# A change to a kernel

A Trainium2 kernel in raw Bass. Each change is traced through the code before it is run; then its result is given, and at the end why.

## The inputs

From the reference program:

~~~python
kernel_name = 'mk_adj_preln_d4_adj_r2_51e902'
~~~

The reference program's inputs, by name, type and shape:

~~~text
x: float32 [32, 256, 256]
adj: int32 [256, 256]
L0_gnn_W: float32 [256, 256]
L0_gnn_a_src: float32 [256]
L0_gnn_a_dst: float32 [256]
L1_gnn_W_heads: float32 [4, 256, 256]
L1_gnn_a_heads: float32 [4, 512]
L1_gnn_W_out: float32 [1024, 256]
L1_gnn_a_out: float32 [512]
L1_gnn_w1: float32 [256, 256]
L1_gnn_b1: float32 [256]
L1_gnn_w2: float32 [256, 256]
L1_gnn_b2: float32 [256]
L1_gnn_ln_gamma: float32 [256]
L1_gnn_ln_beta: float32 [256]
L2_gnn_W: float32 [256, 512]
L2_gnn_b: float32 [256]
L3_gnn_Wq: float32 [256, 256]
L3_gnn_bq: float32 [256]
L3_gnn_Wk: float32 [256, 256]
L3_gnn_bk: float32 [256]
L3_gnn_Wv: float32 [256, 256]
L3_gnn_bv: float32 [256]
L3_gnn_Wo: float32 [256, 256]
L3_gnn_bo: float32 [256]
~~~

## The kernel

This version passes the check below. Parts that the changes do not touch are left out, as marked.

~~~python
from contextlib import ExitStack
import concourse.bass as bass
from concourse import mybir
f32 = mybir.dt.float32
f32r = mybir.dt.float32r
i32 = mybir.dt.int32
ALU = mybir.AluOpType
ACT = mybir.ActivationFunctionType
AX = mybir.AxisListType
P = 128
NB, N, D = 32, 256, 256
T = N // P
K = D // P
H1 = 4
H3 = 8
DH = D // H3
SLOTS = 4
ITERS = NB // SLOTS
EPS = 1e-5
MASKED = -1e30
SLOPE = [0.2] + [0.01] * (H1 + 1)
GATS = 2 + H1
ROUNDS = GATS + H3
SCALE = float(DH) ** -0.5
LN0, LN1, LNF, LN2, LN3 = range(5)
NLN = 5
TURN = {LN0: 0, LN1: 1, LN2: 2, LN3: 3}
def slot_steps():
    def norm(n):
        out = [("stats", n), ("coef", n), ("norm", n)]
        return out + ([("turn", n), ("hi", n), ("lo", n)] if n in TURN else [])
    def soften(g):
        return [("dst", g), ("dmax", g), ("leak", g), ("logit", g), ("prob", g)]
    def mix(g):
        return [("pturn", g), ("pvals", g), ("mix", g)]
    def elu(e):
        return [("expo", e), ("elu", e), ("eturn", e), ("eT", e)]
    first = norm(LN0) + [("proj", 0), ("vals", 0), ("sd", 0)] + soften(0) + mix(0) + [("x0", 0)]
    first += norm(LN1)
    for p in range(1, 5):
        first += [("proj", p), ("vals", p)]
    first += [("sdp", 0), ("sd", 1)]
    first += soften(1)
    for h in range(H1):
        if h + 1 < H1:
            a, b = soften(h + 2), mix(h + 1) + elu(h)
            first += [a[0], a[1], b[0], a[2], b[1], a[3], b[2], a[4], *b[3:]]
        else:
            first += mix(h + 1) + elu(h)
    second = [("proj", 5), ("vals", 5), ("sd", 2)] + soften(5) + mix(5) + elu(H1)
    second += [("up", 0), ("relu", 0), ("down", 0), ("ysum", 0)] + norm(LNF) + [("gain", 0), ("x1", 0)]
    second += norm(LN2) + [("msg", 0), ("mhi", 0), ("mlo", 0), ("self", 0), ("nbr", 0), ("x2", 0)]
    second += norm(LN3) + [("q", 0), ("k", 0), ("qs", 0), ("ks", 0), ("v", 0), ("vs", 0)]
    second += [("score", 0), ("smax", 0), ("sprob", 0)]
    for h in range(H3):
        a = [("score", h + 1), ("smax", h + 1), ("sprob", h + 1)] if h + 1 < H3 else []
        b = [("spturn", h), ("spvals", h), ("smix", h), ("onorm", h)]
        second += [x for pair in zip(a + [None], b) for x in pair if x] if a else b
    second += [("oturn", 0), ("oT", 0), ("wo", 0), ("done", 0)]
    return first, second
def merge(lists):
    at = [(( i + 0.5) / len(one), n, i) for n, one in enumerate(lists) for i in range(len(one))]
    return [lists[n][i] for _, n, i in sorted(at)]
def build(nc, x, adj, W0, a0s, a0d, W1, a1, WO1, aO1, w1, b1, w2, b2, gam, bet, W2, b2g,
          Wq, bq, Wk, bk, Wv, bv, Wo, bo, out):
    with ExitStack() as ctx:
        def sb(name, shape, dt=f32):
            return ctx.enter_context(nc.sbuf_tensor(name, [P, *shape], dt))
        def sem(name):
            return ctx.enter_context(nc.semaphore(name))
        def per_slot(name, shape, dt=f32):
            return [sb(f"{name}{s}", shape, dt) for s in range(SLOTS)]
        def sems(name):
            return [sem(f"{name}{s}") for s in range(SLOTS)]
        ident = sb("ident", [P])
        w0h, w0l = sb("w0h", [K, D + 2], f32r), sb("w0l", [K, D + 2], f32r)
        w1h, w1l = sb("w1h", [K, H1 * D], f32r), sb("w1l", [K, H1 * D], f32r)
        a1h, a1l = sb("a1h", [K, 2 * H1], f32r), sb("a1l", [K, 2 * H1], f32r)
# ... lines 79 to 95 left out
        X = per_slot("X", [T, D])
        HN = per_slot("HN", [T, D])
        HH, HL = per_slot("HH", [K, N], f32r), per_slot("HL", [K, N], f32r)
        ST, MV = per_slot("ST", [T, 6]), per_slot("MV", [T, 2])
        VE, NM, RS, NMR = (per_slot(n, [T]) for n in ("VE", "NM", "RS", "NMR"))
        VAL = per_slot("VAL", [T, H1 * D])
        SD = per_slot("SD", [T, 2 * H1])
        NAS = per_slot("NAS", [T, H1])
        SMX = [per_slot(f"SMX{j}_", [T]) for j in range(2)]
        NDM, U, NMX = per_slot("NDM", [T]), per_slot("U", [T]), per_slot("NMX", [T])
        LG = per_slot("LG", [T, N])
        LK = per_slot("LK", [T, N])
        PR = per_slot("PR", [T, N])
        PT = per_slot("PT", [T, N])
        SUM = [per_slot(f"SUM{j}_", [T]) for j in range(2)]
        RI = [per_slot(f"RI{j}_", [T]) for j in range(2)]
        EL = per_slot("EL", [T, D])
        ET = per_slot("ET", [H1 * K, N])
        EX, F1, Y = HN, PT, LK
        MH, ML = HH, HL
        XB = EL
        OT = [v[:, 0:K, :] for v in ET]
        XO = [v[:, K:2 * K, :] for v in ET]
        SG = [LG, LK]
        QT = [v[:, :, 0:N] for v in VAL]
        KT = [v[:, :, N:2 * N] for v in VAL]
        VV = [v[:, :, 2 * N:3 * N] for v in VAL]
        O3 = [v[:, :, 3 * N:4 * N] for v in VAL]
        def banks(name):
            return [ctx.enter_context(nc.psum_tensor(f"{name}{s}", [P, 512], f32)) for s in range(SLOTS)]
        bankA, bankB = banks("bankA"), banks("bankB")
        AB = [[bankA[s], bankB[s]] for s in range(SLOTS)]
        def s_bank(s, h):
            return AB[s][1 - h % 2]
        def t_bank(s, h):
            return AB[s][1 - h % 2]
        HN_BANK = {LN0: 0, LN1: 1, LN2: 0, LN3: 1}
        def dst_bank(s, g):
            return AB[s][1 if g == 1 else 0]
        def m_bank(s, h):
            return AB[s][h % 2]
        def two(ap):
            return ap[:, :].rearrange("p (t n) -> p t n", t=2)
        w_in = [sem(f"w_in{j}") for j in range(4)]
        set_dve, set_pool, set_pe = sem("set_dve"), sem("set_pool"), sem("set_pe")
        reducing = sem("reducing")
        x_in, stored = sems("x_in"), sems("stored")
        stats, coef_up, normed = sems("stats"), sems("coef_up"), sems("normed")
        turned, hi_up, lo_up = sems("turned"), sems("hi_up"), sems("lo_up")
        dst_up, dmax_up, leak_up, logit_up = (sems(n) for n in ("dst_up", "dmax_up", "leak_up", "logit_up"))
        prob_up, pturned, pvals_up, mixed = sems("prob_up"), sems("pturned"), sems("pvals_up"), sems("mixed")
        rinv_up, score_up, smax_up, o_up = sems("rinv_up"), sems("score_up"), sems("smax_up"), sems("o_up")
        expo_up, elu_up, eturned, eT_up = sems("expo_up"), sems("elu_up"), sems("eturned"), sems("eT_up")
        xb_up, side_up, done = sems("xb_up"), sems("side_up"), sems("done")
        product = sems("product")
        moved = sems("moved")
        taken = sems("taken")
        PROJ0, PROJ1, PARTS, PROJ5, UP, DOWN, MSG, NBR, Q, KEY, V, WO = 1, 2, 6, 7, 8, 9, 10, 11, 12, 13, 14, 15
        PRODUCTS = 15
        M_VAL0, M_VAL1, M_VAL5, M_RELU, M_MSG, M_Q, M_V, M_O, MOVES = 1, 2, 6, 7, 8, 9, 10, 11, 11
        T_SD0, T_SD1, T_SD5, T_MSG, T_OWN, T_KEY, TAKES = 1, 2, 3, 4, 5, 6, 6
        first, second = slot_steps()
        GA, GB = list(range(SLOTS // 2)), list(range(SLOTS // 2, SLOTS))
        def tag(steps, group, late):
            return [[(name, s, late, arg) for name, arg in steps] for s in group]
        def walk(eng, handlers):
            def run(steps, it):
                for name, s, late, arg in steps:
                    if name in handlers:
                        handlers[name](s, it + late if late else it, arg)
            run(merge(tag(first, GA, 0)), 0)
            with eng.Fori(0, ITERS - 1) as it:
                run(merge(tag(second, GA, 0) + tag(first, GB, 0)), it)
                run(merge(tag(first, GA, 1) + tag(second, GB, 0)), it)
            run(merge(tag(second, GA, 0) + tag(first, GB, 0)), ITERS - 1)
            run(merge(tag(second, GB, 0)), ITERS - 1)
        def wait(eng, s_, it, per_pass, n):
            eng.wait_ge(s_, it * per_pass + n)
        raw = {n: ET[0][:, 2 * j:2 * j + 2, :] for j, n in enumerate(("Wq", "Wk", "Wv", "Wo"))}
        raw2 = VAL[0][:, 0:2, 0:2 * D]
        raw0 = VAL[0][:, :, 2 * D:3 * D]
        raw1 = VAL[1][:, :, :]
        adji = PR[0][:, :, :].bitcast(i32)
        adjf = PR[1]
        av = ET[1]
        junk = LK[0]
        brow = LK[1][:, 0, 0:P]
        a0b = EL[0]
        aOb = EL[1]
        WA, WA1 = sb("WA", [K, 2]), sb("WA1", [K, 2 * H1])
        whole = slice(0, D)
        TURNS = [(adjT, None, whole), (wqh, wql, whole), (wkh, wkl, whole), (wvh, wvl, whole),
                 (w2h, w2l, slice(0, D)), (w2h, w2l, slice(D, 2 * D)), (woT, None, whole)]
        TURN_SRC = [adjf[:, :, :], raw["Wq"], raw["Wk"], raw["Wv"], raw2[:, :, 0:D], raw2[:, :, D:2 * D], raw["Wo"]]
        TURN_MARKS = [17, 19, 21, 23, 25, 27, 28]
        SET_ALL = 29
        turn_marks = []
        w_counts = []
        with nc.Block() as block:
            @block.sync
            def _(sp):
                def bc(v):
                    return v.partition_broadcast(P)
                g0 = [(adji, adj.rearrange("(t p) n -> p t n", p=P)),
                      (wup[:, :, :], w1.rearrange("(t p) n -> p t n", p=P)),
                      (wdown[:, :, :], w2.rearrange("(t p) n -> p t n", p=P)),
                      (wout[:, :, 0:D], WO1.rearrange("(t p) n -> p t n", p=P))]
                g1 = [(raw0, W0.rearrange("(t p) n -> p t n", p=P)),
                      (a0b[:, 0, :], bc(a0s)), (a0b[:, 1, :], bc(a0d)),
                      (aOb[:, 0, :], bc(aO1[0:D])), (aOb[:, 1, :], bc(aO1[D:2 * D]))]
                g1 += [(raw1[:, :, h * D:(h + 1) * D], W1[h].rearrange("(t p) n -> p t n", p=P)) for h in range(H1)]
                g1 += [(av[:, 2 * h + j, :], bc(a1[h, j * D:(j + 1) * D])) for h in range(H1) for j in range(2)]
                g2 = [(raw[n], w.rearrange("(t p) n -> p t n", p=P))
                      for n, w in (("Wq", Wq), ("Wk", Wk), ("Wv", Wv), ("Wo", Wo))]
                g2 += [(raw2, W2.rearrange("(t p) n -> p t n", p=P))]
                g3 = [(degb[:, 0, :], bc(b2g)), (degb[:, 1, :], bc(b2g)), (ffnb[:, :], bc(b2)),
                      (gamb[:, :], bc(gam)), (betb[:, :], bc(bet)), (bob[:, :], bc(bo))]
                g3 += [(brow[2 * j:2 * j + 2, :], v.rearrange("(t p) -> t p", p=P)) for j, v in enumerate((b1, bq, bk, bv))]
                for j, g in enumerate((g0, g1, g2, g3)):
                    for dst, src in g:
                        sp.dma_start(dst, src).then_inc(w_in[j], 16)
                w_counts.extend(16 * len(g) for g in (g0, g1, g2, g3))
                def rows(dram, it, s):
                    return dram[bass.ds(it * SLOTS + s, 1), :, :].rearrange("a (t p) d -> p (a t) d", p=P)
                for s in range(SLOTS):
                    sp.dma_start(X[s][:, :, :], rows(x, 0, s)).then_inc(x_in[s], 16)
                with sp.Fori(0, ITERS - 1) as it:
                    for s in range(SLOTS):
                        wait(sp, xb_up[s], it, 3, 3)
                        wait(sp, normed[s], it, NLN, NLN)
                        sp.dma_start(X[s][:, :, :], rows(x, it + 1, s)).then_inc(x_in[s], 16)
                        wait(sp, done[s], it, 1, 1)
                        sp.dma_start(rows(out, it, s), XO[s]).then_inc(stored[s], 16)
                for s in range(SLOTS):
                    wait(sp, done[s], ITERS - 1, 1, 1)
                    sp.dma_start(rows(out, ITERS - 1, s), XO[s]).then_inc(stored[s], 16)
                for s in range(SLOTS):
                    sp.wait_ge(stored[s], 16 * ITERS + 1)
            @block.gpsimd
            def _(pool):
                pool.memset(ident[:, :], 0.0).then_inc(set_pool, 1)
                pool.memset(minus_half[:, :], -0.5).then_inc(set_pool, 1)
                pool.memset(zero[:, :], 0.0).then_inc(set_pool, 1)
                pool.wait_ge(set_pool, 3)
                pool.affine_select(out=ident[:, :], in_=ident[:, :], compare_op=ALU.not_equal, fill=1.0,
                                   base=0, pattern=[[-1, P]], channel_multiplier=1).then_inc(set_pool, 1)
                pool.wait_ge(set_dve, SET_ALL)
                def coef(s, it, n):
                    wait(pool, stats[s], it, NLN, n + 1)
                    pool.tensor_tensor(NM[s][:, :], zero[:, :], MV[s][:, :, 0], ALU.subtract)
                    pool.tensor_scalar(VE[s][:, :], MV[s][:, :, 1], EPS, 1.0, ALU.add, ALU.mult)
                    pool.drain()
                    pool.tensor_tensor(RS[s][:, :], VE[s][:, :], minus_half[:, :], ALU.pow)
                    pool.drain()
                    pool.tensor_tensor(NMR[s][:, :], NM[s][:, :], RS[s][:, :], ALU.mult).then_inc(coef_up[s], 1)
                    if n == LN2:
                        add_bias(s, it, 1)
                    if n == LN3:
                        add_bias(s, it, 2)
                def add_bias(s, it, j):
                    for t in range(T):
                        b = (betb[:, :], degb[:, t, :], bob[:, :])[j]
                        ins = pool.tensor_tensor(XB[s][:, t, :], X[s][:, t, :], b, ALU.add)
                    ins.then_inc(xb_up[s], 1)
                def gb(s, it, _):
                    wait(pool, eturned[s], it, H1 + 1, H1 + 1)
                    for t in range(T):
                        ins = pool.tensor_tensor(EL[s][:, t, :], EL[s][:, t, :], ffnb[:, :], ALU.add)
                    ins.then_inc(side_up[s], 1)
                def gain(s, it, _):
                    wait(pool, normed[s], it, NLN, LNF + 1)
                    for t in range(T):
                        ins = pool.tensor_tensor(Y[s][:, t, :], HN[s][:, t, :], gamb[:, :], ALU.mult)
                    ins.then_inc(side_up[s], 1)
                    add_bias(s, it, 0)
                walk(pool, {"coef": coef, "up": gb, "gain": gain})
            @block.scalar
            def _(act):
                act.wait_ge(set_dve, SET_ALL)
                def norm(s, it, n):
                    wait(act, coef_up[s], it, NLN, n + 1)
                    f = ACT.Identity if n == LNF else ACT.Relu
                    src = Y if n == LNF else X
                    for t in range(T):
                        ins = act.activation(HN[s][:, t, :], src[s][:, t, :], f, bias=NMR[s][:, t:t + 1],
                                             scale=RS[s][:, t:t + 1])
                    ins.then_inc(normed[s], 1)
                def hi(s, it, n):
                    wait(act, turned[s], it, 5, TURN[n] + 1)
                    act.activation(HH[s][:, :, :], two(AB[s][HN_BANK[n]]), ACT.Copy).then_inc(hi_up[s], 1)
                def vals(s, it, p):
                    wait(act, product[s], it, PRODUCTS, PROJ5 if p == 5 else PROJ0 + p)
                    if p in (0, 5):
                        for t in range(T):
                            ins = act.activation(VAL[s][:, t, 0:D], AB[s][t][:, 0:D], ACT.Copy)
                    else:
                        t, c = (p - 1) // 2, (p - 1) % 2
                        ins = act.activation(VAL[s][:, t, c * 512:(c + 1) * 512], AB[s][(p - 1) % 2][:, :], ACT.Copy)
                    ins.then_inc(moved[s], 1)
                def leak(s, it, g):
                    wait(act, dmax_up[s], it, GATS, g + 1)
                    h = g - 1 if 1 <= g <= H1 else 0
                    for t in range(T):
                        ins = act.activation(LK[s][:, t, :], LG[s][:, t, :], ACT.Identity,
                                             bias=NAS[s][:, t, h:h + 1], scale=SLOPE[g])
                    ins.then_inc(leak_up[s], 1)
                def prob(s, it, g):
                    wait(act, logit_up[s], it, GATS, g + 1)
                    for t in range(T):
                        ins = act.activation(PR[s][:, t, :], LG[s][:, t, :], ACT.Exp,
                                             bias=NMX[s][:, t:t + 1], scale=-1.0, accum_out=SUM[g % 2][s][:, t:t + 1])
                    ins.then_inc(prob_up[s], 1)
                def sprob(s, it, h):
                    wait(act, smax_up[s], it, H3, h + 1)
                    r = GATS + h
                    for t in range(T):
                        ins = act.activation(PR[s][:, t, :], SG[h % 2][s][:, t, :], ACT.Exp,
                                             bias=SMX[h % 2][s][:, t:t + 1], scale=-1.0,
                                             accum_out=SUM[r % 2][s][:, t:t + 1])
                    ins.then_inc(prob_up[s], 1)
                def pvals(s, it, r):
                    wait(act, pturned[s], it, ROUNDS, r + 1)
                    bank = bankB[s] if r < GATS else t_bank(s, r - GATS)
                    act.activation(PT[s][:, :, :], two(bank), ACT.Copy).then_inc(pvals_up[s], 1)
                def expo(s, it, e):
                    wait(act, rinv_up[s], it, ROUNDS, e + 2)
                    wait(act, mixed[s], it, ROUNDS, e + 2)
                    g = e + 1
                    for t in range(T):
                        ins = act.activation(EX[s][:, t, :], bankA[s][:, t * D:(t + 1) * D], ACT.Exp,
                                             scale=RI[g % 2][s][:, t:t + 1])
                    ins.then_inc(expo_up[s], 1)
                def relu(s, it, _):
                    wait(act, product[s], it, PRODUCTS, UP)
                    for t in range(K):
                        ins = act.activation(F1[s][:, t, :], bankA[s][:, t * N:(t + 1) * N], ACT.Relu, bias=b1c[:, t:t + 1])
                    ins.then_inc(moved[s], 1)
                def mhi(s, it, _):
                    wait(act, product[s], it, PRODUCTS, MSG)
                    for t in range(T):
                        ins = act.activation(MH[s][:, t, :], AB[s][t][:, D:2 * D], ACT.Copy)
                    ins.then_inc(moved[s], 1)
                def qs(s, it, _):
                    wait(act, product[s], it, PRODUCTS, Q)
                    for t in range(K):
                        ins = act.activation(QT[s][:, t, :], bankA[s][:, t * N:(t + 1) * N], ACT.Identity, bias=bqc[:, t:t + 1])
                    ins.then_inc(moved[s], 1)
                def vs(s, it, _):
                    wait(act, product[s], it, PRODUCTS, V)
                    act.activation(VV[s], two(bankA[s]), ACT.Copy).then_inc(moved[s], 1)
                def oT(s, it, _):
                    wait(act, turned[s], it, 5, 5)
                    act.activation(OT[s], two(bankA[s]), ACT.Copy).then_inc(moved[s], 1)
# ... lines 349 to 352 left out
            def _(dve):
                count = [0]
                def mark(ins):
                    count[0] += 1
                    ins.then_inc(set_dve, 1)
                def split(hi, lo, src):
                    mark(dve.tensor_copy(hi, src))
                    dve.wait_ge(set_dve, count[0])
                    mark(dve.tensor_tensor(lo, src, hi.bitcast(f32), ALU.subtract))
# ... lines 362 to 371 left out
                mark(dve.tensor_scalar(ffnb[:, :], ffnb[:, :], -1.0, None, ALU.add))
                def dot(dst, rows, vec):
                    dve.tensor_tensor_reduce(out=junk[:, 0, :], in0=rows, in1=vec, scale=1.0, scalar=0.0,
                                             op0=ALU.mult, op1=ALU.add, accum_out=dst)
                    dve.drain()
# ... lines 377 to 406 left out
                assert turn_marks == TURN_MARKS, turn_marks
                def stats_(s, it, n):
                    if n == LN0:
                        wait(dve, x_in[s], it, 16, 16)
                    src = Y if n == LNF else X
                    for t in range(T):
                        dve.bn_stats(ST[s][:, t, :], src[s][:, t, :])
                    dve.drain()
                    for t in range(T):
                        ins = dve.bn_aggr(MV[s][:, t, :], ST[s][:, t, :])
                    ins.then_inc(stats[s], 1)
                def lo(s, it, n):
                    wait(dve, hi_up[s], it, 4, TURN[n] + 1)
                    dve.tensor_tensor(HL[s][:, :, :], two(AB[s][HN_BANK[n]]), HH[s][:, :, :].bitcast(f32),
                                      ALU.subtract).then_inc(lo_up[s], 1)
                def sd(s, it, l):
                    heads = H1 if l == 1 else 1
                    if l == 1:
                        wait(dve, product[s], it, PRODUCTS, PARTS)
                        dve.tensor_copy(SD[s][:, :, :], bankA[s][:, 0:4 * H1].rearrange("p (t n) -> p t n", t=T))
                    else:
                        wait(dve, moved[s], it, MOVES, M_VAL5 if l else M_VAL0)
                        for t in range(T):
                            dve.tensor_copy(SD[s][:, t, 0:2], AB[s][t][:, D:D + 2])
                    dve.drain()
                    dve.tensor_scalar(NAS[s][:, :, 0:heads], SD[s][:, :, 0:heads], -SLOPE[l], None,
                                      ALU.mult).then_inc(taken[s], 1)
                def dmax(s, it, g):
                    wait(dve, dst_up[s], it, GATS, g + 1)
                    if g:
                        wait(dve, prob_up[s], it, ROUNDS, g)
# ... lines 438 to 447 left out
                    dve.scalar_tensor_tensor(NMX[s][:, :], U[s][:, :], SLOPE[g], U[s][:, :], ALU.mult, ALU.min)
                def logit(s, it, g):
                    wait(dve, leak_up[s], it, GATS, g + 1)
                    h = g - 1 if 1 <= g <= H1 else 0
                    for t in range(T):
                        ins = dve.scalar_tensor_tensor(LG[s][:, t, :], LG[s][:, t, :], SD[s][:, t, h:h + 1],
                                                       LK[s][:, t, :], ALU.subtract, ALU.min)
                    ins.then_inc(logit_up[s], 1)
                def rinv(s, it, r):
                    wait(dve, prob_up[s], it, ROUNDS, r + 1)
                    ins = dve.reciprocal(RI[r % 2][s][:, :], SUM[r % 2][s][:, :])
                    if r == 0:
                        dve.drain()
                        ins = dve.tensor_tensor(RI[0][s][:, :], RI[0][s][:, :], linked[:, :], ALU.mult)
                    ins.then_inc(rinv_up[s], 1)
                def x0(s, it, _):
                    dve.drain()
                    wait(dve, mixed[s], it, ROUNDS, 1)
                    for t in range(T):
                        ins = dve.scalar_tensor_tensor(X[s][:, t, :], bankA[s][:, t * D:(t + 1) * D], RI[0][s][:, t:t + 1],
                                                       X[s][:, t, :], ALU.mult, ALU.add)
                    dve.drain()
                def elu(s, it, e):
                    g = e + 1
                    if e:
                        wait(dve, eturned[s], it, H1 + 1, e)
                    wait(dve, expo_up[s], it, H1 + 1, e + 1)
                    for t in range(T):
                        dve.tensor_scalar(EL[s][:, t, :], bankA[s][:, t * D:(t + 1) * D], RI[g % 2][s][:, t:t + 1],
                                          0.0, ALU.mult, ALU.max)
                    dve.drain()
                    dve.scalar_tensor_tensor(EL[s][:, :, :], EX[s][:, :, :], 1.0, EL[s][:, :, :], ALU.min,
                                             ALU.add).then_inc(elu_up[s], 1)
                def eT(s, it, e):
                    if e == 1:
                        dve.wait_ge(stored[s], it * 16 + 1)
                    wait(dve, eturned[s], it, H1 + 1, e + 1)
                    dst = OT[s] if e == H1 else ET[s][:, 2 * e:2 * e + 2, :]
                    dve.tensor_scalar(dst, two(bankB[s]), -1.0, None, ALU.add).then_inc(eT_up[s], 1)
                def ysum(s, it, _):
                    wait(dve, side_up[s], it, 2, 1)
                    wait(dve, product[s], it, PRODUCTS, DOWN)
                    dve.tensor_tensor(Y[s][:, :, :], two(bankB[s]), EL[s][:, :, :], ALU.add)
                    dve.drain()
                def x1(s, it, _):
                    wait(dve, xb_up[s], it, 3, 1)
                    wait(dve, side_up[s], it, 2, 2)
                    dve.tensor_tensor(X[s][:, :, :], Y[s][:, :, :], XB[s][:, :, :], ALU.add)
                    dve.drain()
                def mlo(s, it, _):
                    wait(dve, moved[s], it, MOVES, M_MSG)
                    for t in range(T):
                        ins = dve.tensor_tensor(ML[s][:, t, :], AB[s][t][:, D:2 * D], MH[s][:, t, :].bitcast(f32),
                                                ALU.subtract)
                    ins.then_inc(taken[s], 1)
                def own(s, it, _):
                    wait(dve, xb_up[s], it, 3, 2)
                    for t in range(T):
                        ins = dve.scalar_tensor_tensor(X[s][:, t, :], AB[s][t][:, 0:D], deg[:, t:t + 1],
                                                       XB[s][:, t, :], ALU.mult, ALU.add)
                    ins.then_inc(taken[s], 1)
                    dve.drain()
                def x2(s, it, _):
                    wait(dve, product[s], it, PRODUCTS, NBR)
                    dve.tensor_tensor(X[s][:, :, :], two(bankA[s]), X[s][:, :, :], ALU.add)
                    dve.drain()
                def ks(s, it, _):
                    wait(dve, product[s], it, PRODUCTS, KEY)
                    for t in range(K):
                        ins = dve.tensor_scalar(KT[s][:, t, :], bankB[s][:, t * N:(t + 1) * N], bkc[:, t:t + 1], None, ALU.add)
                    ins.then_inc(taken[s], 1)
                def smax(s, it, h):
                    wait(dve, score_up[s], it, H3, h + 1)
                    if h >= 2:
                        wait(dve, prob_up[s], it, ROUNDS, GATS + h - 1)
                    dve.sem_inc(reducing, 1)
                    for t in range(T):
                        ins = dve.tensor_tensor_reduce(out=SG[h % 2][s][:, t, :], in0=s_bank(s, h)[:, t * N:(t + 1) * N],
                                                       in1=mask[:, t, :], scale=-SCALE, scalar=3.0e38, op0=ALU.add,
                                                       op1=ALU.min, accum_out=SMX[h % 2][s][:, t:t + 1])
                    ins.then_inc(smax_up[s], 1)
                def onorm(s, it, h):
                    r = GATS + h
                    rinv(s, it, r)
                    dve.drain()
                    wait(dve, mixed[s], it, ROUNDS, r + 1)
                    for t in range(T):
                        ins = dve.tensor_scalar(O3[s][:, t, h * DH:(h + 1) * DH], m_bank(s, h)[:, t * DH:(t + 1) * DH],
                                                RI[r % 2][s][:, t:t + 1], None, ALU.mult)
                    ins.then_inc(o_up[s], 1)
                def finish(s, it, _):
                    wait(dve, xb_up[s], it, 3, 3)
                    wait(dve, product[s], it, PRODUCTS, WO)
                    dve.tensor_tensor(XO[s], two(bankB[s]), XB[s][:, :, :], ALU.add).then_inc(done[s], 1)
                for s in range(SLOTS):
                    dve.sem_inc(stored[s], 1)
                walk(dve, {"stats": stats_, "lo": lo, "sd": sd, "dmax": dmax, "logit": logit, "pvals": rinv, "x0": x0,
                           "elu": elu, "eT": eT, "ysum": ysum, "x1": x1, "mlo": mlo, "self": own, "x2": x2,
                           "ks": ks, "smax": smax, "onorm": onorm, "done": finish})
            @block.tensor
            def _(pe):
                pe.wait_ge(set_pool, 4)
                pe.wait_ge(w_in[2], w_counts[2])
                pe.wait_ge(set_dve, 1)
                pe.wait_ge(w_in[3], w_counts[3])
                pe.transpose(bankB[0][:, 0:4 * K], brow[0:4 * K, :], ident[0:4 * K, 0:4 * K]).then_inc(set_pe, 1)
                n = 0
                for hi, lo, cols in TURNS:
                    n += 1
                    if n > 2:
                        pe.wait_ge(set_dve, TURN_MARKS[n - 3])
                    for k in range(K):
# ... lines 560 to 570 left out
                def three(bank, stat, mov):
                    ops = [(k, a, b) for k in range(K) for a, b in ((0, 0), (0, 1), (1, 0))]
                    for n, (k, a, b) in enumerate(ops):
                        last = pe.matmul(bank, stat(a, k), mov(b, k), start=(n == 0), stop=(n == len(ops) - 1))
                    return last
                def turn(s, it, n):
                    wait(pe, normed[s], it, NLN, n + 1)
                    for k in range(K):
                        for t in range(T):
                            last = pe.transpose(AB[s][HN_BANK[n]][:, k * N + t * P:k * N + (t + 1) * P],
                                                HN[s][:, t, k * P:(k + 1) * P], ident[:, :])
                    last.then_inc(turned[s], 1)
                def h_tile(s, t):
                    return lambda a, k: (HH, HL)[a][s][:, k, t * P:(t + 1) * P]
                def h_all(s):
                    return lambda a, k: (HH, HL)[a][s][:, k, :]
                def proj(s, it, p):
                    if p == 0:
                        wait(pe, lo_up[s], it, 4, 1)
# ... lines 590 to 605 left out
                    last.then_inc(product[s], 1)
                def sdp(s, it, _):
                    wait(pe, moved[s], it, MOVES, M_VAL1 + 2)
                    for t in range(T):
                        last = three(bankA[s][:, t * 2 * H1:(t + 1) * 2 * H1], h_tile(s, t),
                                     lambda b, k: (a1h, a1l)[b][:, k, :])
                    last.then_inc(product[s], 1)
                def dst(s, it, g):
                    wait(pe, taken[s], it, TAKES, T_SD0 if g == 0 else T_SD5 if g == 5 else T_SD1)
                    if g == 1:
                        wait(pe, moved[s], it, MOVES, M_VAL1 + 3)
                    if 3 <= g <= H1:
                        wait(pe, elu_up[s], it, H1 + 1, g - 2)
                    c = H1 + g - 1 if 1 <= g <= H1 else 1
                    for t in range(T):
                        last = pe.transpose(dst_bank(s, g)[:, t * P:(t + 1) * P], SD[s][:, t, c:c + 1].to_broadcast([P, P]),
                                            ident[:, :])
                    last.then_inc(dst_up[s], 1)
                def pturn(s, it, r):
                    wait(pe, prob_up[s], it, ROUNDS, r + 1)
                    bank = bankB[s] if r < GATS else t_bank(s, r - GATS)
                    if 2 <= r <= H1:
                        wait(pe, eT_up[s], it, H1 + 1, r - 1)
                    if r > GATS:
                        wait(pe, o_up[s], it, H3, r - GATS)
                    for j in range(T):
                        for t in range(T):
                            last = pe.transpose(bank[:, j * N + t * P:j * N + (t + 1) * P],
                                                PR[s][:, t, j * P:(j + 1) * P], ident[:, :])
                    last.then_inc(pturned[s], 1)
                def mix(s, it, g):
                    wait(pe, pvals_up[s], it, ROUNDS, g + 1)
                    if 1 <= g < H1:
                        wait(pe, dmax_up[s], it, GATS, g + 2)
                    if g == H1:
                        wait(pe, elu_up[s], it, H1 + 1, g - 1)
                    h = g - 1 if 1 <= g <= H1 else 0
                    for t in range(T):
                        for j in range(T):
                            last = pe.matmul(bankA[s][:, t * D:(t + 1) * D], PT[s][:, j, t * P:(t + 1) * P],
                                             VAL[s][:, j, h * D:(h + 1) * D], start=(j == 0), stop=(j == T - 1))
                    last.then_inc(mixed[s], 1)
                def eturn(s, it, e):
                    wait(pe, elu_up[s], it, H1 + 1, e + 1)
                    for k in range(K):
                        for t in range(T):
                            last = pe.transpose(bankB[s][:, k * N + t * P:k * N + (t + 1) * P],
                                                EL[s][:, t, k * P:(k + 1) * P], ident[:, :])
                    last.then_inc(eturned[s], 1)
                def up(s, it, _):
                    wait(pe, eT_up[s], it, H1 + 1, H1 + 1)
                    for t in range(K):
                        for k in range(K):
                            last = pe.matmul(bankA[s][:, t * N:(t + 1) * N], wup[:, k, t * P:(t + 1) * P], OT[s][:, k, :],
                                             start=(k == 0), stop=(k == K - 1))
                    last.then_inc(product[s], 1)
                def down(s, it, _):
                    wait(pe, moved[s], it, MOVES, M_RELU)
                    for t in range(T):
                        for k in range(K):
                            last = pe.matmul(bankB[s][:, t * D:(t + 1) * D], F1[s][:, k, t * P:(t + 1) * P], wdown[:, k, :],
                                             start=(k == 0), stop=(k == K - 1))
                    last.then_inc(product[s], 1)
                def msg(s, it, _):
                    wait(pe, lo_up[s], it, 4, 3)
                    for t in range(T):
                        last = three(AB[s][t][:, :], h_tile(s, t), lambda b, k: (w2h, w2l)[b][:, k, :])
                    last.then_inc(product[s], 1)
                def nbr(s, it, _):
                    wait(pe, taken[s], it, TAKES, T_OWN)
                    for t in range(T):
                        ops = [(j, m) for j in range(T) for m in (MH, ML)]
                        for n, (j, m) in enumerate(ops):
                            last = pe.matmul(bankA[s][:, t * D:(t + 1) * D], adjT[:, j, t * P:(t + 1) * P], m[s][:, j, :],
                                             start=(n == 0), stop=(n == len(ops) - 1))
                    last.then_inc(product[s], 1)
                def q(s, it, _):
                    wait(pe, lo_up[s], it, 4, 4)
                    for t in range(K):
                        last = three(bankA[s][:, t * N:(t + 1) * N],
                                     lambda a, k: (wqh, wql)[a][:, k, t * P:(t + 1) * P], h_all(s))
                    last.then_inc(product[s], 1)
                def k_(s, it, _):
                    for t in range(K):
                        last = three(bankB[s][:, t * N:(t + 1) * N],
                                     lambda a, k: (wkh, wkl)[a][:, k, t * P:(t + 1) * P], h_all(s))
                    last.then_inc(product[s], 1)
                def v(s, it, _):
                    wait(pe, moved[s], it, MOVES, M_Q)
                    for t in range(T):
                        last = three(bankA[s][:, t * D:(t + 1) * D], h_tile(s, t), lambda b, k: (wvh, wvl)[b][:, k, :])
                    last.then_inc(product[s], 1)
                def score(s, it, h):
                    if h == 0:
                        wait(pe, taken[s], it, TAKES, T_KEY)
                    elif h == 1:
                        wait(pe, moved[s], it, MOVES, M_V)
                    else:
                        wait(pe, pvals_up[s], it, ROUNDS, GATS + h - 1)
                    o, r = (h * DH) // P, (h * DH) % P
                    for t in range(T):
                        last = pe.matmul(s_bank(s, h)[:, t * N:(t + 1) * N], QT[s][r:r + DH, o, t * P:(t + 1) * P],
                                         KT[s][r:r + DH, o, :], start=True, stop=True)
                    last.then_inc(score_up[s], 1)
                def spturn(s, it, h):
                    pturn(s, it, GATS + h)
                def smix(s, it, h):
                    wait(pe, pvals_up[s], it, ROUNDS, GATS + h + 1)
                    if h + 1 < H3:
                        wait(pe, smax_up[s], it, H3, h + 2)
                    for t in range(T):
                        for j in range(T):
                            last = pe.matmul(m_bank(s, h)[:, t * DH:(t + 1) * DH], PT[s][:, j, t * P:(t + 1) * P],
                                             VV[s][:, j, h * DH:(h + 1) * DH], start=(j == 0), stop=(j == T - 1))
                    last.then_inc(mixed[s], 1)
                def oturn(s, it, _):
                    wait(pe, o_up[s], it, H3, H3)
                    for k in range(K):
                        for t in range(T):
                            last = pe.transpose(bankA[s][:, k * N + t * P:k * N + (t + 1) * P],
                                                O3[s][:, t, k * P:(k + 1) * P], ident[:, :])
                    last.then_inc(turned[s], 1)
                def wo(s, it, _):
                    wait(pe, moved[s], it, MOVES, M_O)
                    for t in range(T):
                        for k in range(K):
                            last = pe.matmul(bankB[s][:, t * D:(t + 1) * D], OT[s][:, k, t * P:(t + 1) * P], woT[:, k, :],
                                             start=(k == 0), stop=(k == K - 1))
                    last.then_inc(product[s], 1)
# ... lines 735 to 737 left out
_INS = ['x', 'adj', 'L0_gnn_W', 'L0_gnn_a_src', 'L0_gnn_a_dst', 'L1_gnn_W_heads', 'L1_gnn_a_heads', 'L1_gnn_W_out',
# ... lines 739 to 741 left out
def kernel(**inputs):
# ... lines 743 to 748 left out
    for name in _INS:
        a = _np.ascontiguousarray(inputs[name])
        arrays[f"in_{name}"] = a
        args.append(nc.dram_tensor(f"in_{name}", a.shape, _mybir.dt.from_np(a.dtype), kind="ExternalInput").ap())
    out = nc.dram_tensor("out_dram", (NB, N, D), _mybir.dt.float32, kind="ExternalOutput").ap()
# ... lines 754 to 757 left out
~~~

## The check

Each version is built for the chip and then run in the instruction-level simulator with its race detector on. The run must end, and the outputs must be finite and agree with the reference within bounds. A version can fail by a data race, a semaphore race, a deadlock, NaN or inf, wrong values, a read of memory that it has not written, or a refusal by the build. The simulator fills memory that was never written with NaN and refuses most reads of bytes that still belong to an earlier tile.

## Change 1, to the kernel above

~~~diff
--- before.py
+++ after.py
@@ -25,42 +25,159 @@
 LN0, LN1, LNF, LN2, LN3 = range(5)
 NLN = 5
 TURN = {LN0: 0, LN1: 1, LN2: 2, LN3: 3}
-def slot_steps():
-    def norm(n):
-        out = [("stats", n), ("coef", n), ("norm", n)]
-        return out + ([("turn", n), ("hi", n), ("lo", n)] if n in TURN else [])
-    def soften(g):
-        return [("dst", g), ("dmax", g), ("leak", g), ("logit", g), ("prob", g)]
-    def mix(g):
-        return [("pturn", g), ("pvals", g), ("mix", g)]
+HOP = 110
+STEPS = {"stats": ("D", 910), "coef": ("G", 1500), "norm": ("A", 986), "turn": ("P", 430), "hi": ("A", 478),
+         "lo": ("D", 602), "proj": ("P", 1290), "vals": ("A", 478), "sdp": ("P", 330), "sd": ("D", 260),
+         "dst": ("P", 214), "dmax": ("D", 1000), "leak": ("A", 800), "logit": ("D", 792), "prob": ("A", 984),
+         "pturn": ("P", 430), "pvals": ("A", 478), "rinv": ("D", 120), "mix": ("P", 1710), "x0": ("D", 880),
+         "expo": ("A", 716), "elu": ("D", 1478), "eturn": ("P", 430), "eT": ("D", 598), "up": ("P", 1710),
+         "relu": ("A", 716), "gb": ("G", 1370), "down": ("P", 1710), "ysum": ("D", 700), "gain": ("G", 1370),
+         "x1": ("D", 700), "msg": ("P", 2560), "mhi": ("A", 528), "mlo": ("D", 670), "self": ("D", 880),
+         "nbr": ("P", 860), "x2": ("D", 700), "q": ("P", 1290), "k": ("P", 1290), "v": ("P", 1290), "qs": ("A", 716),
+         "ks": ("D", 784), "vs": ("A", 478), "score": ("P", 860), "smax": ("D", 688), "sprob": ("A", 984),
+         "spturn": ("P", 430), "spvals": ("A", 478), "smix": ("P", 250), "onorm": ("D", 320), "oturn": ("P", 430),
+         "oT": ("A", 478), "wo": ("P", 1710), "done": ("D", 602)}
+LONG_STEPS = {("proj", 5): 6900, ("vals", 0): 742, ("vals", 5): 742}
+AHEAD = (0.0, 0.07, 0.17, 0.3)
+def cost(step):
+    return LONG_STEPS.get(step, STEPS[step[0]][1]) + HOP
+def pass_steps():
+    after = {}
+    def add(step, *before):
+        after[step] = [b for b in before if b]
+    def norm(n, x):
+        add(("stats", n), x)
+        add(("coef", n), ("stats", n))
+        add(("norm", n), ("coef", n))
+        if n in TURN:
+            add(("turn", n), ("norm", n))
+            add(("hi", n), ("turn", n))
+            add(("lo", n), ("hi", n))
+    def soften(g, *before):
+        inner = 1 < g <= H1
+        add(("dst", g), ("dst", g - 1) if inner else None, *before)
+        add(("dmax", g), ("dst", g), ("prob", g - 1) if inner else None)
+        add(("leak", g), ("dmax", g))
+        add(("logit", g), ("leak", g))
+        add(("prob", g), ("logit", g), ("pturn", g - 1) if inner else None)
+    def mix(g, *before):
+        add(("pturn", g), ("prob", g), *before)
+        add(("pvals", g), ("pturn", g))
+        add(("rinv", g), ("prob", g))
+        add(("mix", g), ("pvals", g), ("dmax", g + 1) if 1 <= g < H1 else None)
     def elu(e):
-        return [("expo", e), ("elu", e), ("eturn", e), ("eT", e)]
-    first = norm(LN0) + [("proj", 0), ("vals", 0), ("sd", 0)] + soften(0) + mix(0) + [("x0", 0)]
-    first += norm(LN1)
+        add(("expo", e), ("mix", e + 1), ("rinv", e + 1))
+        add(("elu", e), ("expo", e))
+        add(("eturn", e), ("elu", e))
+        add(("eT", e), ("eturn", e))
+    norm(LN0, None)
+    add(("proj", 0), ("lo", LN0))
+    add(("vals", 0), ("proj", 0))
+    add(("sd", 0), ("vals", 0))
+    soften(0, ("sd", 0))
+    mix(0)
+    add(("x0", 0), ("mix", 0), ("rinv", 0))
+    norm(LN1, ("x0", 0))
     for p in range(1, 5):
-        first += [("proj", p), ("vals", p)]
-    first += [("sdp", 0), ("sd", 1)]
-    first += soften(1)
+        add(("proj", p), ("lo", LN1), ("proj", p - 1), ("vals", p - 2) if p > 2 else None)
+        add(("vals", p), ("proj", p))
+    add(("sdp", 0), ("vals", 3), ("proj", 4))
+    add(("sd", 1), ("sdp", 0))
+    soften(1, ("sd", 1), ("vals", 4))
     for h in range(H1):
         if h + 1 < H1:
-            a, b = soften(h + 2), mix(h + 1) + elu(h)
-            first += [a[0], a[1], b[0], a[2], b[1], a[3], b[2], a[4], *b[3:]]
-        else:
-            first += mix(h + 1) + elu(h)
-    second = [("proj", 5), ("vals", 5), ("sd", 2)] + soften(5) + mix(5) + elu(H1)
-    second += [("up", 0), ("relu", 0), ("down", 0), ("ysum", 0)] + norm(LNF) + [("gain", 0), ("x1", 0)]
-    second += norm(LN2) + [("msg", 0), ("mhi", 0), ("mlo", 0), ("self", 0), ("nbr", 0), ("x2", 0)]
-    second += norm(LN3) + [("q", 0), ("k", 0), ("qs", 0), ("ks", 0), ("v", 0), ("vs", 0)]
-    second += [("score", 0), ("smax", 0), ("sprob", 0)]
-    for h in range(H3):
-        a = [("score", h + 1), ("smax", h + 1), ("sprob", h + 1)] if h + 1 < H3 else []
-        b = [("spturn", h), ("spvals", h), ("smix", h), ("onorm", h)]
-        second += [x for pair in zip(a + [None], b) for x in pair if x] if a else b
-    second += [("oturn", 0), ("oT", 0), ("wo", 0), ("done", 0)]
-    return first, second
-def merge(lists):
-    at = [(( i + 0.5) / len(one), n, i) for n, one in enumerate(lists) for i in range(len(one))]
-    return [lists[n][i] for _, n, i in sorted(at)]
+            soften(h + 2, ("sd", 1), ("elu", h - 1) if h else None)
+        mix(h + 1, ("eT", h - 1) if h else None)
+        elu(h)
+    add(("proj", 5), ("eT", H1 - 1))
+    add(("vals", 5), ("proj", 5))
+    add(("sd", 2), ("vals", 5))
+    soften(5, ("sd", 2))
+    mix(5)
+    elu(H1)
+    add(("up", 0), ("eT", H1))
+    add(("relu", 0), ("up", 0))
+    add(("gb", 0), ("eturn", H1))
+    add(("down", 0), ("relu", 0))
+    add(("ysum", 0), ("down", 0), ("gb", 0))
+    norm(LNF, ("ysum", 0))
+    add(("gain", 0), ("norm", LNF))
+    add(("x1", 0), ("gain", 0))
+    norm(LN2, ("x1", 0))
+    add(("msg", 0), ("lo", LN2))
+    add(("mhi", 0), ("msg", 0))
+    add(("mlo", 0), ("mhi", 0))
+    add(("self", 0), ("mlo", 0))
+    add(("nbr", 0), ("self", 0))
+    add(("x2", 0), ("nbr", 0))
+    norm(LN3, ("x2", 0))
+    add(("q", 0), ("lo", LN3))
+    add(("k", 0), ("q", 0))
+    add(("qs", 0), ("q", 0))
+    add(("ks", 0), ("k", 0))
+    add(("v", 0), ("k", 0), ("qs", 0))
+    add(("vs", 0), ("v", 0))
+    for h in range(-1, H3):
+        j = h + 1
+        if j < H3:
+            add(("score", j), ("ks", 0), ("qs", 0), ("score", j - 1) if j else ("v", 0), ("vs", 0) if j == 1 else None,
+                ("spvals", j - 2) if j > 1 else None)
+            add(("smax", j), ("score", j), ("smax", j - 1) if j else None, ("sprob", j - 2) if j > 1 else None)
+            add(("sprob", j), ("smax", j), ("spturn", j - 1) if j else None)
+        if h >= 0:
+            add(("spturn", h), ("sprob", h), ("onorm", h - 1) if h else None)
+            add(("spvals", h), ("spturn", h))
+            add(("rinv", GATS + h), ("sprob", h))
+            add(("smix", h), ("spvals", h), ("smax", h + 1) if j < H3 else None)
+            add(("onorm", h), ("smix", h), ("rinv", GATS + h))
+    add(("oturn", 0), ("onorm", H3 - 1))
+    add(("oT", 0), ("oturn", 0))
+    add(("wo", 0), ("oT", 0))
+    add(("done", 0), ("wo", 0))
+    placed = {}
+    def place(step):
+        if step not in placed:
+            for b in after[step]:
+                place(b)
+            placed[step] = after[step]
+    for step in after:
+        place(step)
+    return placed
+def interleave(after, items):
+    here = set(items)
+    before = {x: [(x[0], x[1], b) for b in after[x[2]]] +
+                 ([(x[0], x[1] - 1, ("done", 0))] if x[2] == ("stats", 0) else []) for x in items}
+    follow = {x: [] for x in items}
+    for x in items:
+        for b in before[x]:
+            if b in here:
+                follow[b].append(x)
+    chain = {}
+    for x in reversed(items):
+        chain[x] = cost(x[2]) + max([chain[y] for y in follow[x]], default=0)
+    order = []
+    free, ended = dict.fromkeys("PDAG", 0), {}
+    for rounds in range(3):
+        missing = {x: sum(b in here for b in before[x]) for x in items}
+        able = {e: {} for e in "PDAG"}
+        def enable(x):
+            able[STEPS[x[2][0]][0]][x] = max([ended.get((b[0], rounds + b[1], b[2]), 0) for b in before[x]], default=0)
+        for x in items:
+            if not missing[x]:
+                enable(x)
+        order = []
+        for _ in items:
+            start, e = min((max(free[e], min(able[e].values())), e) for e in "PDAG" if able[e])
+            x = max((x for x in able[e] if able[e][x] <= start), key=lambda x: (chain[x], -x[0]))
+            del able[e][x]
+            free[e] = start + cost(x[2]) - HOP
+            ended[(x[0], rounds + x[1], x[2])] = start + cost(x[2])
+            order.append((start, len(order), x))
+            for y in follow[x]:
+                missing[y] -= 1
+                if not missing[y]:
+                    enable(y)
+    return [x for _, _, x in sorted(order)]
 def build(nc, x, adj, W0, a0s, a0d, W1, a1, WO1, aO1, w1, b1, w2, b2, gam, bet, W2, b2g,
           Wq, bq, Wk, bk, Wv, bv, Wo, bo, out):
     with ExitStack() as ctx:
@@ -154,21 +271,26 @@
         PRODUCTS = 15
         M_VAL0, M_VAL1, M_VAL5, M_RELU, M_MSG, M_Q, M_V, M_O, MOVES = 1, 2, 6, 7, 8, 9, 10, 11, 11
         T_SD0, T_SD1, T_SD5, T_MSG, T_OWN, T_KEY, TAKES = 1, 2, 3, 4, 5, 6, 6
-        first, second = slot_steps()
-        GA, GB = list(range(SLOTS // 2)), list(range(SLOTS // 2, SLOTS))
-        def tag(steps, group, late):
-            return [[(name, s, late, arg) for name, arg in steps] for s in group]
+        after = pass_steps()
+        starts = {}
+        for st in after:
+            starts[st] = max([starts[b] + cost(b) for b in after[st]], default=0)
+        line = sorted(after, key=lambda st: starts[st])
+        span = max(starts[st] + cost(st) for st in after)
+        cut = [next(i for i, st in enumerate(line) if starts[st] >= f * span) for f in AHEAD]
+        lead_in = interleave(after, [(s, 0, st) for s in range(SLOTS) for st in line[:cut[s]]])
+        body = interleave(after, [y for s in range(SLOTS) for y in
+                                  [(s, 0, st) for st in line[cut[s]:]] + [(s, 1, st) for st in line[:cut[s]]]])
+        lead_out = interleave(after, [(s, 0, st) for s in range(SLOTS) for st in line[cut[s]:]])
         def walk(eng, handlers):
-            def run(steps, it):
-                for name, s, late, arg in steps:
+            def run(order, it):
+                for s, late, (name, arg) in order:
                     if name in handlers:
                         handlers[name](s, it + late if late else it, arg)
-            run(merge(tag(first, GA, 0)), 0)
+            run(lead_in, 0)
             with eng.Fori(0, ITERS - 1) as it:
-                run(merge(tag(second, GA, 0) + tag(first, GB, 0)), it)
-                run(merge(tag(first, GA, 1) + tag(second, GB, 0)), it)
-            run(merge(tag(second, GA, 0) + tag(first, GB, 0)), ITERS - 1)
-            run(merge(tag(second, GB, 0)), ITERS - 1)
+                run(body, it)
+            run(lead_out, ITERS - 1)
         def wait(eng, s_, it, per_pass, n):
             eng.wait_ge(s_, it * per_pass + n)
         raw = {n: ET[0][:, 2 * j:2 * j + 2, :] for j, n in enumerate(("Wq", "Wk", "Wv", "Wo"))}
@@ -268,7 +390,7 @@
                         ins = pool.tensor_tensor(Y[s][:, t, :], HN[s][:, t, :], gamb[:, :], ALU.mult)
                     ins.then_inc(side_up[s], 1)
                     add_bias(s, it, 0)
-                walk(pool, {"coef": coef, "up": gb, "gain": gain})
+                walk(pool, {"coef": coef, "gb": gb, "gain": gain})
             @block.scalar
             def _(act):
                 act.wait_ge(set_dve, SET_ALL)
@@ -528,7 +650,6 @@
                     ins.then_inc(smax_up[s], 1)
                 def onorm(s, it, h):
                     r = GATS + h
-                    rinv(s, it, r)
                     dve.drain()
                     wait(dve, mixed[s], it, ROUNDS, r + 1)
                     for t in range(T):
@@ -541,7 +662,7 @@
                     dve.tensor_tensor(XO[s], two(bankB[s]), XB[s][:, :, :], ALU.add).then_inc(done[s], 1)
                 for s in range(SLOTS):
                     dve.sem_inc(stored[s], 1)
-                walk(dve, {"stats": stats_, "lo": lo, "sd": sd, "dmax": dmax, "logit": logit, "pvals": rinv, "x0": x0,
+                walk(dve, {"stats": stats_, "lo": lo, "sd": sd, "dmax": dmax, "logit": logit, "rinv": rinv, "x0": x0,
                            "elu": elu, "eT": eT, "ysum": ysum, "x1": x1, "mlo": mlo, "self": own, "x2": x2,
                            "ks": ks, "smax": smax, "onorm": onorm, "done": finish})
             @block.tensor
~~~

### Trace

1. The diff, in its order.
   - `slot_steps`/`merge` are replaced by a cost table `STEPS`, `AHEAD = (0.0, 0.07, 0.17, 0.3)`, a dependency graph `pass_steps()` and a list scheduler `interleave()`.
   - `build` computes `cut[s]`, `lead_in`, `body` and `lead_out`. `walk` runs one `body` in each of the 7 `Fori` trips. Every slot's position in the queues of PE, DVE, ACT and Pool changes, and with it the order of all per-slot semaphores.
   - The Pool handler key goes from `"up"` to `"gb"`.
   - `onorm` no longer calls `rinv`. DVE's `rinv` becomes a step of its own, where it used to ride on `"pvals"`.
   - The `sync` block is not touched: loads of X, stores of XO, `x_in`, `stored`.

2. Where do the cuts fall? Summing `cost` along the longest path:
   - LN0 ends at 5566, `proj 0` at 6966, `sd 0` at 8188, `dmax 0` at 9622, `prob 0` at 12528, `x0` at 16466, `lo LN1` at 22032.
   - `prob 1` ends at 32782, and `eT 3` at about 59200.
   - `proj 5` ends near 66200, `x1` near 89700, `lo LN3` near 107700, `done` near 134200.
   - The cut times are about 0, 9400, 22800 and 40300. Slot 0 is not ahead. Slot 1 is ahead through `dmax 0`, slot 2 through `proj 1`, slot 3 through `pvals 2`.

3. Is PR still protected? `prob` waits only for `logit_up`. The wait on `pturned` sits in `pvals` on the same ACT queue, but the graph gives `prob g` the edge `pturn g-1`, not `pvals g-1`.
   - Both become able from the same `pturn`, `pvals` never later, so the larger `chain` decides.
   - `pvals g-1` reaches `pturn g` through mix, expo, elu, eturn and eT, about 6070 before `pturn`. `prob g` reaches it in 1094.
   - Through `dmax g+1` to `prob g+1`, `prob g` takes about 4016, against about 8070 for `pvals`.
   - For attention, `spvals` to `spturn` costs 588+360+430 = 1378 against 1094.
   - Slot 3's cut keeps `pvals 2` and leaves out `prob 3` (start about 41400), so the truncated chains do not reverse a pair. `pvals` stays first.

4. Is `rinv` safe in its new place? It waits for `prob_up` r+1.
   - RI[g%2] is rewritten by `rinv g+2`, after `prob g+2`, which follows `pturn g+1`, then `eT g-1`, then `elu g-1`, the last reader. `expo`, the ACT reader, is closed by `expo_up`.
   - SUM follows the same chain.
   - In attention, `onorm` depends on `("rinv", GATS + h)`, and its `dve.drain()` still stands between the write of RI and the read. `x0` also begins with a drain.

5. Do the counted semaphores keep their per-slot order?
   - `product`: proj 0, 1 to 4 chained, sdp after proj 4, proj 5, up, down, msg, nbr, q, k, v (after k), wo. This matches 1 to 15.
   - `moved`: vals 0, vals 1 to 4, vals 5, relu, mhi, qs, vs, oT gives 11 increments.
   - `taken`: sd three times, mlo, self, ks gives 6.
   - `side_up`: `gb` precedes `gain`, since `ysum` depends on `gb`. `xb_up` has 3 increments, in the order gain, LN2, LN3.

6. Banks at the head rounds: `proj 3` has the edge `vals 1`, and `sdp` waits for `M_VAL1 + 2`, which is vals 3. `dst 1` into bankB waits for `M_VAL1 + 3`. `mix 1` into bankA waits for `dmax_up` of round 2. These hold.

7. Do waits outside the graph agree with the new order? The graph links `stats 0` of the next pass only to its own slot's `done`. The handler also has `if n == LN0: wait(dve, x_in[s], it, 16, 16)`. The next X comes from SP, whose loop runs slots 0, 1, 2, 3 in strict sequence: `wait(sp, done[s], it, 1, 1)` and the store of slot s come before the load of slot s+1. So the load of X[3] for pass 1 is issued only after `done[0]`, `done[1]` and `done[2]` reach 1. That is a cross-slot dependency absent from `after`.

8. Where does DVE's queue put those steps in body trip 0? Slot 0 contributes its whole pass, with `done 0` as its last step and a chain of only 712. Slot 3 contributes the remaining 70 percent of pass 0, then `stats 0` to `pvals 2` of pass 1.
   - `(3, 1, ("stats", 0))` has a chain of about 40500 still behind it.
   - All four slots have total chains near 134000, and each engine picks the longest remaining chain among the ready steps. The slots therefore advance together.
   - Slot 3 reaches `stats 0` near 70 percent of the body, while slot 0's `done` comes near 100 percent.
   - For the reverse order, slot 3 would have to fall about 40000 behind although it wins whenever its chain is the longer. Slots 2 and 1 are in the same position, near 83 and 93 percent.

9. Run by hand, it = 0.
   - `x_in[3]` stands at 16 from the initial load. `stats_(3, 1, LN0)` waits for 1*16+16 = 32, and DVE stops there.
   - SP is at s = 0. It waits for `xb_up[0]` ≥ 3 and `normed[0]` ≥ 5, then needs `done[0]` ≥ 1 before slots 1 to 3.
   - `finish(0, 0)`, which increments `done[0]`, lies behind the stopped instruction in DVE's queue. So do slot 0's remaining `stats`, `lo`, `smax` and `onorm` steps, so SP may be stuck even earlier.
   - The cycle is closed: DVE waits on SP's load of X[3], SP waits on slot 0, and slot 0 waits on DVE. The Trainium skill describes the Vector queue as strict FIFO, so nothing behind the wait can overtake it.

10. Could the older pattern have hidden this? Formerly `done` of slots 0 and 1 fell in the first half of the loop and their next `stats` in the second, while slots 2 and 3 began a pass only in the next trip. That fitted SP's ascending order. The new offsets put the highest slot furthest ahead, opposite to SP's order.

11. Ranking. The lead-in uses only X loads issued before SP's loop, so it runs. No race was found before the stop: PR, RI, SUM and the banks are closed by steps 3 to 6. The body of `dmax` and the waits inside `proj` are partly left out, and nothing rests on them. The forecast is a hang in the first body trip, with DVE on `x_in[3]` ≥ 32 and SP unable to pass slot 0.

Verdict before the run: it deadlocks (chance of passing: 4 in 100).

### Result

The version deadlocked.

~~~text
DeadlockException: Deadlock detected!
simulate(): machine quiescent with 27 timeline(s) still parked — deadlock:
  core 0 I-1222: parked on SemWait { wait: SyncWait { sync_type: semaphore, id: 123, ant_name: Some("coef_up3"), wait_mode: sem_ge_reg, wait_value: None, wait_reg: Some("Activation_tmp_1219") }, receive_overhead_ns: 8 }
  core 0 I-3170: parked on SemWait { wait: SyncWait { sync_type: semaphore, id: 111, ant_name: Some("x_in3"), wait_mode: sem_ge_reg, wait_value: None, wait_reg: Some("DVE_tmp_3167") }, receive_overhead_ns: 7 }
  core 0 I-402: parked on SemWait { wait: SyncWait { sync_type: semaphore, id: 119, ant_name: Some("stats3"), wait_mode: sem_ge_reg, wait_value: None, wait_reg: Some("Pool_tmp_399") }, receive_overhead_ns: 35 }
[cut]
~~~

## Trying a fix

Steps 7 to 9 found it: DVE is parked on `x_in3`; `stats3` starves Pool and `coef_up3` ACT, and the rest is cut. SP must serve slots in the order in which `body` finishes them, 3 down to 0; dropping `AHEAD` would undo the change.

~~~diff
--- before.py
+++ after.py
@@ -343,5 +343,5 @@
                     sp.dma_start(X[s][:, :, :], rows(x, 0, s)).then_inc(x_in[s], 16)
                 with sp.Fori(0, ITERS - 1) as it:
-                    for s in range(SLOTS):
+                    for s in reversed(range(SLOTS)):
                         wait(sp, xb_up[s], it, 3, 3)
                         wait(sp, normed[s], it, NLN, NLN)
~~~

Slot 3 can load and store without waiting for slot 0. For each next slot, `done` of the slot above has about 13000 or more of chain left over the waiting `stats 0`, so it should stand earlier in `body`. The same loads and stores are issued, so `x_in` and `stored` keep their counts. The risk is an order in `body` that departs from this estimate, or a race on PR or a bank which the deadlock hid. Chance of passing: 85 in 100.

The patched version passed the check.

The pass confirms that reversing SP's loop cures the cycle; it was not run on a chip. The compute schedule stays whole, but in SP's loop each load of slots 2 to 0 still follows the `done` of the slot above, and from the second trip on slot 3's load follows slot 0's `done` of the trip before. "SP must serve slots" in that order is too strong: loads and stores placed in `body` order would serve too. Dropping `AHEAD` would take back only the head starts between slots and keep the new scheduler, so it would not undo the whole change. The forecast's "each next slot" fails for slot 0: its `AHEAD` is 0.0, so its next `stats 0` is in the next trip.

## Why change 1 failed

The rule, from the code: a wait must not stand ahead of work that its increment needs. Before the change, slots 0 and 1 finished in the first half of a trip before restarting in the second, and slots 2 and 3 restarted only in the next trip, so SP's ascending order met no such wait. The Trainium skill's page on debugging hangs lists unsatisfiable waits as a cause, so a chip would hang too (not run).

The trace in hindsight. The forecast was right, and steps 7 and 9, which decide it, hold. Recounted, the path sums in step 2 hold too (`lo LN1` at 22032, `prob 1` at 32782, `done` at 134214), and so do the cuts.

Step 8 placed the steps by chain length instead of running the scheduler; the park on `x_in3` settles that DVE stops at slot 3's load first. That it happens in the first trip remains likely only, since the message prints no value. The clean verdicts of steps 3 to 6 fit the pass of the patched version, which keeps the same `interleave`.

One remark in step 11 is too wide: that nothing rests on the omitted parts of `dmax` and `proj`. That holds for the hang, but not for step 6. The edge from `vals 1` to `proj 3` only orders the schedule, and the wait that would guard bankA between ACT and PE would likely stand in the omitted lines of `proj`. No second fault showed.

To carry over. When a change reorders the work of several slots on the compute queues, trace every queue left with its old order, the DMA issuer above all, for cross-slot waits that the new dependency graph does not contain.
